# FP4 weight quantisation moved from the Vector engine in layer 1 to GpSimd in layer 0, with block scales still on the Vector engine

A Trainium2 kernel in raw Bass, reviewed for correctness before it was run.

## The reference

~~~python
import numpy as np
import jax
import jax.numpy as jnp
def _softmax(x, axis=-1):
    return jax.nn.softmax(x, axis=axis)
def _gelu(x):
    return jax.nn.gelu(x, approximate=True)
def _silu(x):
    return jax.nn.silu(x)
def _sigmoid(x):
    return jax.nn.sigmoid(x)
def _layernorm(x, axis=-1, eps=1e-05):
    m = jnp.mean(x, axis=axis, keepdims=True)
    v = jnp.var(x, axis=axis, keepdims=True)
    return (x - m) / jnp.sqrt(v + eps)
def _scatter_add(tgt, idx, src, axis=0):
    return tgt.at[idx].add(src)
def _segment_sum(src, seg, n):
    return jax.ops.segment_sum(src, seg, n)
kernel_name = 'mk_xattn_ffn_d2_seqx_r4_316195'
def setup_inputs(seed: int=0):
    np.random.seed(seed)
    _w = jnp.asarray
    def _rec_inputs():
        import jax
        import jax.numpy as jnp
        _rk = jax.random.key(seed)
        x = 7.22e-05 + 1 * jax.random.normal(jax.random.fold_in(_rk, 1), (16, 112, 256), jnp.float32)
        _lenS = 112 - jax.random.randint(jax.random.fold_in(_rk, 7), (16,), 0, max(1, 112 // 4) + 1, jnp.int32)
        _lenS2 = 375 - jax.random.randint(jax.random.fold_in(_rk, 8), (16,), 0, max(1, 375 // 4) + 1, jnp.int32)
        _ctx_1024P = jax.random.normal(jax.random.fold_in(_rk, 11), (16, 16, 256), jnp.float32)
        _ctx_1024c = jax.random.dirichlet(jax.random.fold_in(_rk, 511), 0.3 * jnp.ones((16,), jnp.float32), (16, 375))
        _ctx_1024t = jnp.einsum('bsk,bkd->bsd', _ctx_1024c, _ctx_1024P)
        _ctx_1024t = _ctx_1024t * jax.lax.rsqrt(jnp.mean(jnp.square(_ctx_1024t)) + 1e-12) * 0.953939
        ctx_1024 = 4.13588e-05 + 0.999923 * (_ctx_1024t + 0.3 * jax.random.normal(jax.random.fold_in(_rk, 611), (16, 375, 256), jnp.float32))
        return (x, ctx_1024)
    x, ctx_1024 = _rec_inputs()
    def _L0_xattn_setup():
        import jax, jax.numpy as jnp
        import numpy as np
        HIDDEN = 256
        HEADS = 16
        HEAD_DIM = HIDDEN // HEADS
        key = jax.random.key(seed)
        ks = jax.random.split(key, 11)
        B, N, M, C = (4, 512, 512, HIDDEN)
        s = 1.0 / np.sqrt(C)
        return {'query': jax.random.normal(ks[0], (B, N, C), jnp.float32), 'key': jax.random.normal(ks[1], (B, M, C), jnp.float32), 'value': jax.random.normal(ks[2], (B, M, C), jnp.float32), 'Wq': jax.random.normal(ks[3], (C, C), jnp.float32) * s, 'bq': jnp.zeros((C,), jnp.float32), 'Wk': jax.random.normal(ks[4], (C, C), jnp.float32) * s, 'bk': jnp.zeros((C,), jnp.float32), 'Wv': jax.random.normal(ks[5], (C, C), jnp.float32) * s, 'bv': jnp.zeros((C,), jnp.float32), 'Wo': jax.random.normal(ks[6], (C, C), jnp.float32) * s, 'bo': jnp.zeros((C,), jnp.float32)}
    _L0_xattn_all = _L0_xattn_setup()
    _L0_xattn_in = {k: v for k, v in _L0_xattn_all.items() if k in ('Wq', 'bq', 'Wk', 'bk', 'Wv', 'bv', 'Wo', 'bo')}
    del _L0_xattn_all
    def _L0_ffn_setup():
        import jax, jax.numpy as jnp
        import numpy as np
        B, S, H = (2, 512, 256)
        I = 128
        E_R, E_Z = (32, 8)
        E_T = E_R + E_Z
        K = 6
        SCALE = 2.5
        W_INIT = 0.02
        key = jax.random.key(seed)
        k0, k1, k2, k3 = jax.random.split(key, 4)
        return {'hidden_states': jax.random.normal(k0, (B, S, H), jnp.float32), 'classifier_weight': jax.random.normal(k1, (E_T, H), jnp.float32) * W_INIT, 'e_score_correction_bias': jnp.zeros((E_T,), jnp.float32), 'gate_up_proj': jax.random.normal(k2, (E_T, 2 * I, H), jnp.float32) * W_INIT, 'down_proj': jax.random.normal(k3, (E_R, H, I), jnp.float32) * W_INIT}
    _L0_ffn_all = _L0_ffn_setup()
    _L0_ffn_in = {k: v for k, v in _L0_ffn_all.items() if k in ('classifier_weight', 'e_score_correction_bias', 'gate_up_proj', 'down_proj')}
    del _L0_ffn_all
    def _L1_xattn_setup():
        import jax, jax.numpy as jnp
        import numpy as np
        DIM = 256
        N_HEADS = 16
        HEAD_DIM = DIM // N_HEADS
        SCALE = HEAD_DIM ** (-0.5)
        B, S = (4, 512)
        def _split_heads(t):
            Bc, Sc, _ = t.shape
            return t.reshape(Bc, Sc, N_HEADS, HEAD_DIM).transpose(0, 2, 1, 3)
        key = jax.random.key(seed)
        ks = jax.random.split(key, 12)
        w = lambda k, shp: jax.random.normal(k, shp, dtype=jnp.float32) * 0.02
        return {'x0': jax.random.normal(ks[0], (B, S, DIM), dtype=jnp.float32), 'x1': jax.random.normal(ks[1], (B, S, DIM), dtype=jnp.float32), 'x2': jax.random.normal(ks[2], (B, S, DIM), dtype=jnp.float32), 'Wq': w(ks[3], (DIM, DIM)), 'bq': w(ks[4], (DIM,)), 'Wk': w(ks[5], (DIM, DIM)), 'bk': w(ks[6], (DIM,)), 'Wv': w(ks[7], (DIM, DIM)), 'bv': w(ks[8], (DIM,)), 'Wp': w(ks[9], (DIM, DIM)), 'bp': w(ks[10], (DIM,))}
    _L1_xattn_all = _L1_xattn_setup()
    _L1_xattn_in = {k: v for k, v in _L1_xattn_all.items() if k in ('Wq', 'bq', 'Wk', 'bk', 'Wv', 'bv', 'Wp', 'bp')}
    del _L1_xattn_all
    def _L1_ffn_setup():
        import jax, jax.numpy as jnp
        import numpy as np
        BLOCK = 16
        _GRID = jnp.array([0.0, 0.5, 1.0, 1.5, 2.0, 3.0, 4.0, 6.0], dtype=jnp.float32)
        _MID = jnp.array([0.25, 0.75, 1.25, 1.75, 2.5, 3.5, 5.0], dtype=jnp.float32)
        def fp4_quant_dequant(x):
            shape = x.shape
            xb = x.reshape(shape[:-1] + (shape[-1] // BLOCK, BLOCK))
            scale = jnp.max(jnp.abs(xb), axis=-1, keepdims=True) / 6.0
            scale = jnp.maximum(scale, jnp.float32(1e-12))
            xn = xb / scale
            idx = jnp.searchsorted(_MID, jnp.abs(xn))
            q = _GRID[idx] * jnp.sign(xn) * scale
            return q.reshape(shape)
        def fp4_linear(x, w):
            xq = fp4_quant_dequant(x)
            wq = fp4_quant_dequant(w)
            return jnp.einsum('bsk,nk->bsn', xq, wq)
        key = jax.random.key(seed)
        k1, k2, k3, k4 = jax.random.split(key, 4)
        H, I = (256, 704)
        x = jax.random.normal(k1, (4, 1024, H), dtype=jnp.float32)
        w_gate = jax.random.normal(k2, (I, H), dtype=jnp.float32) * 0.02
        w_up = jax.random.normal(k3, (I, H), dtype=jnp.float32) * 0.02
        w_down = jax.random.normal(k4, (H, I), dtype=jnp.float32) * 0.02
        return {'x': x, 'w_gate': w_gate, 'w_up': w_up, 'w_down': w_down}
    _L1_ffn_all = _L1_ffn_setup()
    _L1_ffn_in = {k: v for k, v in _L1_ffn_all.items() if k in ('w_gate', 'w_up', 'w_down')}
    del _L1_ffn_all
    return {'x': x, 'ctx_1024': ctx_1024, 'L0_xattn_Wq': _L0_xattn_in['Wq'], 'L0_xattn_bq': _L0_xattn_in['bq'], 'L0_xattn_Wk': _L0_xattn_in['Wk'], 'L0_xattn_bk': _L0_xattn_in['bk'], 'L0_xattn_Wv': _L0_xattn_in['Wv'], 'L0_xattn_bv': _L0_xattn_in['bv'], 'L0_xattn_Wo': _L0_xattn_in['Wo'], 'L0_xattn_bo': _L0_xattn_in['bo'], 'L0_ffn_classifier_weight': _L0_ffn_in['classifier_weight'], 'L0_ffn_e_score_correction_bias': _L0_ffn_in['e_score_correction_bias'], 'L0_ffn_gate_up_proj': _L0_ffn_in['gate_up_proj'], 'L0_ffn_down_proj': _L0_ffn_in['down_proj'], 'L1_xattn_Wq': _L1_xattn_in['Wq'], 'L1_xattn_bq': _L1_xattn_in['bq'], 'L1_xattn_Wk': _L1_xattn_in['Wk'], 'L1_xattn_bk': _L1_xattn_in['bk'], 'L1_xattn_Wv': _L1_xattn_in['Wv'], 'L1_xattn_bv': _L1_xattn_in['bv'], 'L1_xattn_Wp': _L1_xattn_in['Wp'], 'L1_xattn_bp': _L1_xattn_in['bp'], 'L1_ffn_w_gate': _L1_ffn_in['w_gate'], 'L1_ffn_w_up': _L1_ffn_in['w_up'], 'L1_ffn_w_down': _L1_ffn_in['w_down']}
def reference(x, ctx_1024, L0_xattn_Wq, L0_xattn_bq, L0_xattn_Wk, L0_xattn_bk, L0_xattn_Wv, L0_xattn_bv, L0_xattn_Wo, L0_xattn_bo, L0_ffn_classifier_weight, L0_ffn_e_score_correction_bias, L0_ffn_gate_up_proj, L0_ffn_down_proj, L1_xattn_Wq, L1_xattn_bq, L1_xattn_Wk, L1_xattn_bk, L1_xattn_Wv, L1_xattn_bv, L1_xattn_Wp, L1_xattn_bp, L1_ffn_w_gate, L1_ffn_w_up, L1_ffn_w_down):
    import jax
    import jax.numpy as jnp
    def _L0_xattn_ref(query, key, value, Wq, bq, Wk, bk, Wv, bv, Wo, bo):
        import jax, jax.numpy as jnp
        import numpy as np
        HIDDEN = 256
        HEADS = 16
        HEAD_DIM = HIDDEN // HEADS
        B, N, C = query.shape
        M = key.shape[1]
        q = (query @ Wq.T + bq).reshape(B, N, HEADS, HEAD_DIM)
        k = (key @ Wk.T + bk).reshape(B, M, HEADS, HEAD_DIM)
        v = (value @ Wv.T + bv).reshape(B, M, HEADS, HEAD_DIM)
        attn = jnp.einsum('bnhd,bmhd->bnmh', q, k) / np.sqrt(HEAD_DIM)
        attn = jax.nn.softmax(attn, axis=2)
        out = jnp.einsum('bnmh,bmhd->bnhd', attn, v).reshape(B, N, C)
        return out @ Wo.T + bo
    def _L0_ffn_ref(hidden_states, classifier_weight, e_score_correction_bias, gate_up_proj, down_proj):
        import jax, jax.numpy as jnp
        import numpy as np
        B, S, H = (2, 512, 256)
        I = 128
        E_R, E_Z = (32, 8)
        E_T = E_R + E_Z
        K = 6
        SCALE = 2.5
        W_INIT = 0.02
        orig_shape = hidden_states.shape
        x = hidden_states.reshape(-1, H).astype(jnp.float32)
        T = x.shape[0]
        logits = x @ classifier_weight.T
        scores = jax.nn.softmax(logits, axis=-1)
        _, topk_idx = jax.lax.top_k(scores + e_score_correction_bias[None, :], K)
        topk_w = jnp.take_along_axis(scores, topk_idx, axis=1) * SCALE
        w_full = jnp.zeros((T, E_T), jnp.float32).at[jnp.arange(T)[:, None], topk_idx].add(topk_w)
        zero_w = w_full[:, E_R:].sum(axis=-1, keepdims=True)
        out0 = x * zero_w
        routed_w = w_full[:, :E_R].T
        def body(out, xs):
            Wgu, Wd, we = xs
            gate, up = jnp.split(x @ Wgu.T, 2, axis=-1)
            y = jax.nn.silu(gate) * up @ Wd.T
            return (out + we[:, None] * y, None)
        out, _ = jax.lax.scan(body, out0, (gate_up_proj[:E_R], down_proj, routed_w))
        return out.reshape(orig_shape).astype(hidden_states.dtype)
    def _L1_xattn_ref(x0, x1, x2, Wq, bq, Wk, bk, Wv, bv, Wp, bp):
        import jax, jax.numpy as jnp
        import numpy as np
        DIM = 256
        N_HEADS = 16
        HEAD_DIM = DIM // N_HEADS
        SCALE = HEAD_DIM ** (-0.5)
        B, S = (4, 512)
        def _split_heads(t):
            Bc, Sc, _ = t.shape
            return t.reshape(Bc, Sc, N_HEADS, HEAD_DIM).transpose(0, 2, 1, 3)
        q = _split_heads(x0 @ Wq.T + bq)
        k = _split_heads(x1 @ Wk.T + bk)
        v = _split_heads(x2 @ Wv.T + bv)
        dp = -SCALE * jnp.einsum('bhqd,bhkd->bhqk', q, k)
        attn = jax.nn.softmax(dp, axis=-1)
        out = jnp.einsum('bhqk,bhkd->bhqd', attn, v)
        out = out.transpose(0, 2, 1, 3).reshape(x0.shape[0], x0.shape[1], DIM)
        return out @ Wp.T + bp
    def _L1_ffn_ref(x, w_gate, w_up, w_down):
        import jax, jax.numpy as jnp
        import numpy as np
        BLOCK = 16
        _GRID = jnp.array([0.0, 0.5, 1.0, 1.5, 2.0, 3.0, 4.0, 6.0], dtype=jnp.float32)
        _MID = jnp.array([0.25, 0.75, 1.25, 1.75, 2.5, 3.5, 5.0], dtype=jnp.float32)
        def fp4_quant_dequant(x):
            shape = x.shape
            xb = x.reshape(shape[:-1] + (shape[-1] // BLOCK, BLOCK))
            scale = jnp.max(jnp.abs(xb), axis=-1, keepdims=True) / 6.0
            scale = jnp.maximum(scale, jnp.float32(1e-12))
            xn = xb / scale
            idx = jnp.searchsorted(_MID, jnp.abs(xn))
            q = _GRID[idx] * jnp.sign(xn) * scale
            return q.reshape(shape)
        def fp4_linear(x, w):
            xq = fp4_quant_dequant(x)
            wq = fp4_quant_dequant(w)
            return jnp.einsum('bsk,nk->bsn', xq, wq)
        gate = fp4_linear(x, w_gate)
        y = fp4_linear(x, w_up)
        h = jax.nn.silu(gate) * y
        return fp4_linear(h, w_down)
    x = x + _L0_xattn_ref(_layernorm(x, axis=-1), ctx_1024, ctx_1024, L0_xattn_Wq, L0_xattn_bq, L0_xattn_Wk, L0_xattn_bk, L0_xattn_Wv, L0_xattn_bv, L0_xattn_Wo, L0_xattn_bo)
    x = x + _L0_ffn_ref(_layernorm(x, axis=-1), L0_ffn_classifier_weight, L0_ffn_e_score_correction_bias, L0_ffn_gate_up_proj, L0_ffn_down_proj)
    x = x + _L1_xattn_ref(_layernorm(x, axis=-1), ctx_1024, ctx_1024, L1_xattn_Wq, L1_xattn_bq, L1_xattn_Wk, L1_xattn_bk, L1_xattn_Wv, L1_xattn_bv, L1_xattn_Wp, L1_xattn_bp)
    x = x + _L1_ffn_ref(_layernorm(x, axis=-1), L1_ffn_w_gate, L1_ffn_w_up, L1_ffn_w_down)
    return x
_drawn_inputs = setup_inputs
def setup_inputs(seed=0):
    import zlib
    import numpy as np
    out = dict(_drawn_inputs(seed))
    spreads = {'L0_xattn_bq': (0.0, 0.379),
     'L0_xattn_bk': (0.0, 2.0),
     'L0_xattn_bv': (0.0, 0.1),
     'L0_xattn_bo': (0.0, 0.1),
     'L0_ffn_e_score_correction_bias': (0.0, 0.1)}
    factors = {'L0_ffn_gate_up_proj': 8.0,
     'L0_ffn_down_proj': 8.0,
     'L1_xattn_Wq': 8.0,
     'L1_xattn_bq': 64.0,
     'L1_xattn_Wk': 8.0,
     'L1_xattn_bk': 64.0,
     'L1_xattn_bv': 23.546,
     'L1_xattn_bp': 3.341,
     'L1_ffn_w_gate': 4.946,
     'L1_ffn_w_up': 4.713,
     'L1_ffn_w_down': 4.69}
    for name, (base, spread) in spreads.items():
        noise = np.random.default_rng([zlib.crc32(name.encode()), seed]).standard_normal(out[name].shape)
        drawn = base * np.exp(spread * noise) if base else spread * noise
        out[name] = jnp.asarray(drawn.astype(out[name].dtype))
    for name, factor in factors.items():
        out[name] = (out[name] * factor).astype(out[name].dtype)
    return out
~~~

## The kernel before

This version passed the check below.

Parts that the change does not touch are left out, as marked.

~~~python
import numpy as np
import concourse.bass as bass
from concourse import mybir
from contextlib import ExitStack
F32 = mybir.dt.float32
F16 = mybir.dt.float16
U32 = mybir.dt.uint32
ALU = mybir.AluOpType
ACT = mybir.ActivationFunctionType
AX_X = mybir.AxisListType.X
B, S, D = 16, 112, 256
M = 375
KC = 125
NJ = M // KC
H, HD = 16, 16
C2 = D // 128
PAIRS = H // 2
GT, GI = 4, 4
ER, EZ, TOPK, EI = 32, 8, 6, 128
ET = ER + EZ
ESCALE = 2.5
CH = 8
CB = B // CH
CT = CB * S
FI = 704
FCH = [128] * 5 + [64]
NR = 4
NE = 4
PE_FIRST = "R R V V R V V R W R W R R R M"
PE_ORDER = "R R V C C V R C V C R V C R S C R C W C W R C R C T A A C C M O A A"
DVE_ORDER = "max max max max max max normalise max max split copy residual"
ACT_ORDER = "exp exp exp exp values exp exp exp exp last exp exp turned exp exp sums"
NW16 = 3 * 6 * D // 16 // B
EPS = 1e-5
PRED = 1.0 - 2.0 ** -22
MAGIC = 1.5 * 2.0 ** 22
TURNS = [(w, [(a, c, 128 * (a - a0)) for a in range(a0, a1)]) for w in (0, 1) for c in range(C2) for a0, a1 in ((0, 4), (4, 6))]
TURNS += [(2, [(a, c, 256 * (c - c0) + 128 * a) for c in range(c0, c1) for a in (0, 1)])
          for c0, c1 in ((0, 2), (2, 4), (4, 5), (5, 6))]
def wait_from(eng, sem, value):
    if not isinstance(value, int) or value > 0:
        eng.wait_ge(sem, value)
class Chain:
    def __init__(self, eng, sem):
        self.eng, self.sem, self.base, self.i, self.per, self.k = eng, sem, 0, None, 0, 0
    def enter(self, i, per):
        self.i, self.per, self.k = i, per, 0
    def leave(self, trips):
        assert self.k == self.per, f"{self.k} links in a pass, not {self.per}"
        self.base += trips * self.per
        self.i, self.k = None, 0
    def link(self, ins):
        ins.then_inc(self.sem, 1)
        self.k += 1
        if self.i is None:
            self.base += 1
            self.k = 0
# ... lines 58 to 68 left out
def build(nc, x, ctxT, attn, wc, ebias, powers, wgu, wdn, fg, fu, fd, out):
    ctx = ExitStack()
    with ctx:
        def sb(name, shape, dt=F32):
            return ctx.enter_context(nc.sbuf_tensor(name, shape, dt))
        def sem(name):
            return ctx.enter_context(nc.semaphore(name))
        kscr = nc.dram_tensor("kscr", (B, 2, D, M), F16, kind="Internal").ap()
        qscr = nc.dram_tensor("qscr", (B, 2, D, S), F16, kind="Internal").ap()
        X = sb("X", [S, B * D])
# ... lines 79 to 96 left out
        qsp = [sb(f"qsp{p}", [128, 2, C2, S], F16) for p in (0, 1)]
        Kp = sb("Kp", [128, NR * PAIRS * M], F16)
        Qz = sb("Qz", [128, NR * PAIRS * 2 * S], F16)
        Vx = [sb(f"Vx{p}", [128, NJ, H, 32]) for p in (0, 1)]
        Prs = sb("Pr", [128, 2, NJ, H, S])
# ... lines 102 to 108 left out
        On = sb("On", [128, C2, S])
        xT2 = sb("xT2", [128, C2, B * S])
        wc_sb = sb("wc_sb", [128, C2, ET])
        eb_sb = sb("eb_sb", [128, ET])
        W = sb("W", [128, B * ET])
        r8 = sb("r8", [128, B * 8])
        top, rsum, above, zw, zb = (sb(n, [128, B]) for n in ("top", "rsum", "above", "zw", "zb"))
        wgu_sb = [sb(f"wgu{p}", [128, C2, 2 * EI]) for p in range(NE)]
        wdn_sb = [sb(f"wdn{p}", [128, D]) for p in range(NE)]
        pow_sb = sb("pow_sb", [1, ER // 2])
        onecol = sb("onecol", [128, 1])
        used = sb("used", [128, ER])
        used1 = sb("used1", [1, ER])
        words = sb("words", [1, 2])
        iw = sb("iw", [1, 2], U32)
        mask = sb("mask", [1, 1], U32)
        fq = sb("fq", [128, 3 * 6 * D])
        amw, scw, rcw = (sb(n, [128, NW16]) for n in ("amw", "scw", "rcw"))
        NX, NH = D // 16, FI // 16
        amx, amh, rcx, rch = (sb(n, [128, k]) for n, k in (("amx", NX), ("amh", NH), ("rcx", NX), ("rch", NH)))
        scx, sch = ([sb(f"{n}{p}", [128, k]) for p in (0, 1)] for n, k in (("scx", NX), ("sch", NH)))
        spare = Pr[0][:, :, :, :].rearrange("r j h q -> r (j h q)")
        probs, biased, gt, eq, cu, c2 = (spare[0:S, B * ET * n:B * ET * (n + 1)].rearrange("q (b e) -> q b e", e=ET)
                                         for n in range(6))
        spare1 = Pr[1][:, :, :, :].rearrange("r j h q -> r (j h q)")
        hfirst, hrest = ([spare1[:, CT * (2 * n + p):CT * (2 * n + p + 1)] for p in (0, 1)] for n in (0, 1))
        sg, hf, qh = (spare1[:, FI * n:FI * (n + 1)] for n in range(3))
        xq = spare1[:, 3 * FI:3 * FI + D]
        xqT = spare1[:, 3 * FI + D:3 * FI + D + C2 * S].rearrange("p (c q) -> p c q", c=C2)
        hT = spare1[:, 3 * FI + D + C2 * S:3 * FI + D + (C2 + 6) * S].rearrange("p (c q) -> p c q", c=6)
        kfull = [spare1[:, CH * CT + C2 * M * n:CH * CT + C2 * M * (n + 1)].rearrange("p (c m) -> p c m", c=C2)
                 for n in (0, 1)]
        at = 3 * FI + D + (C2 + 6) * S
        qrh, qch = (spare1[:, at + FI * n:at + FI * (n + 1)] for n in range(2))
        at += 2 * FI
        qrx, qcx = (spare1[:, at + D * n:at + D * (n + 1)] for n in range(2))
        fgT, fuT = (spare[:, C2 * FI * n:C2 * FI * (n + 1)].rearrange("p (c o) -> p c o", c=C2) for n in (0, 1))
        fdT = spare[:, 2 * C2 * FI:2 * C2 * FI + 6 * D].rearrange("p (c o) -> p c o", c=6)
        qrw, qcw = (xT2[:, n, 0:16 * NW16] for n in (0, 1))
        ps = ctx.enter_context(nc.psum_tensor("ps", [128, 8, 512], F32))
        psf = ps[:, :, :].rearrange("p k n -> p (k n)")
        LG0, LGW = 2 * 512, 64
        first_weights_loaded = sem("first_weights_loaded")
        x_loaded = sem("x_loaded")
        weights_loaded = sem("weights_loaded")
        ident_ready = sem("ident_ready")
        constants_set = sem("constants_set")
        dve_link = sem("dve_link")
        bias_added = sem("bias_added")
        stats_ready = sem("stats_ready")
        padding_set = sem("padding_set")
        experts_done = sem("experts_done")
        ctx_loaded = [sem(f"ctx_loaded{p}") for p in (0, 1)]
        x_normalised = sem("x_normalised")
# ... lines 163 to 200 left out
        down_weights_loaded = [sem(f"down_weights_loaded{p}") for p in range(NE)]
        used_by_token = sem("used_by_token")
        used_by_chunks = sem("used_by_chunks")
        mask_ready = sem("mask_ready")
        first_gate_up_ready = sem("first_gate_up_ready")
        first_silu_ready = sem("first_silu_ready")
        first_gated = sem("first_gated")
        first_down_ready = sem("first_down_ready")
        first_added = sem("first_added")
        rest_gate_up_ready = sem("rest_gate_up_ready")
        rest_silu_ready = sem("rest_silu_ready")
        rest_gated = sem("rest_gated")
        rest_down_ready = sem("rest_down_ready")
        rest_added = sem("rest_added")
        ffn_weights_loaded = sem("ffn_weights_loaded")
        weights_quantised = sem("weights_quantised")
        weights_turned = sem("weights_turned")
        weights_copied = sem("weights_copied")
        h_gated = sem("h_gated")
        xq_ready = sem("xq_ready")
        xq_is_turned = sem("xq_is_turned")
        xqT_copied = sem("xqT_copied")
        x_scales_ready = sem("x_scales_ready")
        x_divided = sem("x_divided")
        x_rounded = sem("x_rounded")
        h_scales_ready = sem("h_scales_ready")
        h_divided = sem("h_divided")
        h_rounded = sem("h_rounded")
        ffn_gate_ready = sem("ffn_gate_ready")
        ffn_up_ready = sem("ffn_up_ready")
        ffn_silu_ready = sem("ffn_silu_ready")
# ... lines 232 to 244 left out
        def load_mask(eng):
            eng.wait_ge(mask_ready, 1)
            word = eng.value_load(mask[0:1, 0:1])
            return lambda e: word >> e & 1
        @block.sync
        def _(sp):
            for par in (0, 1):
                sp.sem_inc(split_stored[par], 16)
            def load_ctx(b, par):
                sp.dma_start(ctx_sb[par][:, :, :],
                             ctxT[bass.ds(b, 1)].rearrange("b (c p) m -> p (b c) m", p=128)).then_inc(ctx_loaded[par], 16)
            def weight(dst, src, done):
                sp.dma_start(dst[:, :, :], src.rearrange("(c p) o -> p c o", p=128)).then_inc(done, 16)
# ... lines 258 to 276 left out
            for n, w in enumerate((fg, fu)):
                sp.dma_start(fq[:, 6 * D * n:6 * D * n + 5 * D].rearrange("p (t d) -> p t d", d=D),
                             w[0:640, :].rearrange("(t p) d -> p t d", p=128)).then_inc(ffn_weights_loaded, 16)
                sp.dma_start(fq[0:64, 6 * D * n + 5 * D:6 * D * (n + 1)], w[640:704, :]).then_inc(ffn_weights_loaded, 16)
            sp.dma_start(fq[:, 12 * D:12 * D + 2 * FI].rearrange("p (t d) -> p t d", d=FI),
                         fd.rearrange("(t p) d -> p t d", p=128)).then_inc(ffn_weights_loaded, 16)
# ... lines 283 to 292 left out
            for l in (0, 1):
# ... lines 294 to 296 left out
                def load_kq(b):
                    k0, q0 = b % NR * PAIRS * M, b % NR * PAIRS * 2 * S
                    for s in range(3):
                        kd = kscr[b, kslot(s)].rearrange("(p r) m -> r p m", r=32)
                        sp.dma_start(Kp[32 * s:32 * s + 32, k0:k0 + PAIRS * M].rearrange(
                            "r (p m) -> r p m", p=PAIRS), kd).then_inc(kq_loaded[b % NR], 16)
                        for a in (0, 1):
                            qd = qscr[b, qslot(s)].rearrange("(p a r) m -> a r p m", a=2, r=HD)[a]
                            r0 = 32 * s + HD * a
                            sp.dma_start(Qz[r0:r0 + HD, q0:q0 + PAIRS * 2 * S].rearrange(
                                "r (p a q) -> r p a q", p=PAIRS, a=2)[:, :, a, :], qd).then_inc(kq_loaded[b % NR], 16)
                def flatten(b):
                    sp.wait_ge(maxima_copied, B * l + b + 1)
# ... lines 310 to 381 left out
            with sp.Fori(0, B) as i:
                sp.wait_ge(ffn_added, i + 1)
                sp.dma_start(out[bass.ds(i, 1)].rearrange("b q d -> q (b d)"), X[:, bass.ds(i * D, D)]).then_inc(out_stored, 16)
            sp.wait_ge(out_stored, 16 * B)
        @block.gpsimd
        def _(pool):
            nc.gpsimd.memset(onecol[:, :], 1.0).then_inc(constants_set, 1)
            nc.gpsimd.memset(warm[:, :], 0.0).then_inc(constants_set, 1)
            nc.gpsimd.memset(ident[:, :], 0.0).then_inc(ident_ready, 1)
            nc.gpsimd.memset(ident16[:, :], 0.0).then_inc(ident_ready, 1)
            pool.wait_ge(ident_ready, 2)
            for m in (ident, ident16):
                nc.gpsimd.affine_select(out=m[:, :], in_=m[:, :], compare_op=ALU.not_equal, fill=1.0, base=0,
                                        pattern=[[-1, 128]], channel_multiplier=1).then_inc(ident_ready, 1)
            for p in (0, 1):
                nc.gpsimd.memset(Vx[p][:, :, :, :], 1.0).then_inc(padding_set, 1)
            nc.gpsimd.memset(Qz[:, :], 0.0).then_inc(padding_set, 1)
            pool.wait_ge(padding_set, 3)
            nc.gpsimd.memset(Kp[96:128, :], 1.0).then_inc(padding_set, 1)
            pool.wait_ge(padding_set, 4)
            nc.gpsimd.memset(fq[64:128, 5 * D:6 * D], 0.0).then_inc(padding_set, 1)
            nc.gpsimd.memset(fq[64:128, 11 * D:12 * D], 0.0).then_inc(padding_set, 1)
            pool.wait_ge(padding_set, 6)
            nc.gpsimd.memset(fq[:, 12 * D + 2 * FI:18 * D], 0.0).then_inc(padding_set, 1)
            def add_bias(l):
                pool.wait_ge(x_normalised, B * l + B)
                with pool.Fori(0, B) as i:
                    xb = X[:, bass.ds(i * D, D)]
                    nc.gpsimd.tensor_tensor(xb, xb, bo_sb[l][0:S, :], ALU.add).then_inc(bias_added, 1)
            pool.wait_ge(weights_loaded, NW)
            add_bias(0)
            with pool.Fori(0, B // 2) as i:
                for par in (0, 1):
                    pool.wait_ge(keys_high_ready, i * 2 + (B + par + 2))
                    nc.gpsimd.tensor_tensor(ksp[par][:, 1, :, :], kfull[par], ksp[par][:, 0, :, :],
                                            ALU.subtract).then_inc(keys_low_ready, 1)
            add_bias(1)
            G = nc.gpsimd
            def over(dst, src, factor, nb, done):
                blk = lambda t: t[0:S, 0:16 * nb].rearrange("p (b e) -> p b e", e=16)
                G.tensor_tensor(blk(dst), blk(src), factor[0:S, :].rearrange("p (b o) -> p b o", o=1).broadcast_to(
                    [S, nb, 16]), ALU.mult).then_inc(done, 1)
            def x_over(i):
                pool.wait_ge(x_scales_ready, i + 1)
                wait_from(pool, xq_ready, i)
                over(qrx, xn[0], rcx, NX, x_divided)
            def x_back(i, par):
                pool.wait_ge(x_rounded, i + 1)
                wait_from(pool, xq_is_turned, i)
                over(xq, qrx, scx[par], NX, xq_ready)
            def h_over(i):
                pool.wait_ge(h_scales_ready, i + 1)
                wait_from(pool, hq_ready, i)
                over(qrh, hf, rch, NH, h_divided)
            def h_back(i, par):
                pool.wait_ge(h_rounded, i + 1)
                wait_from(pool, hq_is_turned, i)
                over(qh, qrh, sch[par], NH, hq_ready)
            def ffn_batch(i, par, left=3):
# ... lines 441 to 451 left out
            ffn_batch(0, 0)
            with pool.Fori(0, (B - 4) // 2) as i:
                ffn_batch(i * 2 + 1, 1)
                ffn_batch(i * 2 + 2, 0)
# ... lines 456 to 459 left out
        def _(pe):
# ... lines 461 to 474 left out
            for l in (0, 1):
# ... lines 476 to 518 left out
                def score_rows(g, p):
                    if g * PAIRS + p >= 2:
                        pe.wait_ge(row_maximum_taken, g * PAIRS + p - 1)
                    if p == 1 and g > 0:
                        pe.wait_ge(maxima_copied, g)
# ... lines 524 to 623 left out
                if l == 0:
# ... lines 625 to 656 left out
                    pe.wait_ge(experts_xT_copied, B + 2)
                    mm(ps[0:1, 2, 0:ER], onecol[0:S, :], used[0:S, :], start=True, stop=True).then_inc(used_by_chunks, 1)
                    with pe.Fori(0, 2) as i:
                        for par in (0, 1):
# ... lines 661 to 667 left out
                    def gate_up(e, c, bank, done):
                        for half_ in (0, 1):
                            for q in range(C2):
                                last = mm(ps[:, bank, half_ * CT:(half_ + 1) * CT],
                                          wgu_sb[e % NE][:, q, EI * half_:EI * half_ + EI],
                                          xT2[:, q, c * CT:(c + 1) * CT], start=(q == 0), stop=(q == C2 - 1))
                        last.then_inc(done, 1)
                    def down(e, h, bank, done):
                        for v in range(CB):
                            last = mm(ps[0:S, bank, v * D:(v + 1) * D], h[:, v * S:(v + 1) * S], wdn_sb[e % NE][:, :],
                                      start=True, stop=True)
                        last.then_inc(done, 1)
                    def first_gate_up(e):
# ... lines 681 to 699 left out
                    first_gate_up(0)
                    pe.wait_ge(keys_high_ready, 2 * B + 1)
                    for e in range(ER):
                        with pe.If(in_rest(e)):
                            for c in range(1, CH):
                                rest_gate_up(e, c)
                                if c == 1:
                                    first_down(e)
                                else:
                                    rest_down(e, c - 1)
                            first_gate_up(e + 1)
                            rest_down(e, CH - 1)
                        with pe.Else():
                            first_gate_up(e + 1)
                            first_down(e)
            pe.wait_ge(weights_quantised, 9 * B)
            for k, (w, pieces) in enumerate(TURNS):
                if k >= 2:
                    pe.wait_ge(weights_copied, k - 1)
                for a, c, col in pieces:
                    if w < 2:
                        src, r, n = fq[0:FCH[a], (6 * w + a) * D + 128 * c:(6 * w + a) * D + 128 * c + 128], 128, FCH[a]
                    else:
                        at = 12 * D + a * FI + 128 * c
                        src, r, n = fq[:, at:at + FCH[c]], FCH[c], 128
                    last = nc.tensor.transpose(ps[0:r, k % 2, col:col + n], src, ident[0:n, 0:n])
                last.then_inc(weights_turned, 1)
            pe.wait_ge(weights_copied, len(TURNS))
            def turn_xq(i):
                pe.wait_ge(xq_ready, i + 1)
                for c in range(C2):
# ... lines 731 to 777 left out
        def _(act):
            A = nc.scalar.activation
# ... lines 780 to 790 left out
            for l in (0, 1):
# ... lines 792 to 850 left out
                for b in range(B):
                    g, units = g0 + b, iter(range(NJ * GT))
                    for step in ACT_ORDER.split():
                        if step == "exp":
                            exps(g, next(units))
                        elif step == "values" and b < B - 1:
                            values_out(g + 1)
                        elif step == "last" and b < B - 1:
                            last_values_out(g + 1)
                        elif step == "turned" and b > 0:
                            values_turned(g - 1)
                        elif step == "sums":
                            sums_out(g)
                values_turned(g0 + B - 1)
                if l == 0:
                    for par in (0, 1):
                        keys_high(1, B + par, 0, par)
                    with act.Fori(0, B // 2) as i:
                        for par in (0, 1):
                            n = i * 2 + (par + 1)
                            act.wait_ge(router_x_turned, n + 2)
                            act.wait_ge(logits_ready, n)
                            A(xT[par][:, :, :].rearrange("p c q -> p (c q)"), ps[:, par, 0:C2 * S], ACT.Copy).then_inc(router_xT_copied, 1)
                            for c in range(C2):
                                last = A(xT2[:, c, bass.ds((i * 2 + par) * S, S)], ps[:, par, c * S:(c + 1) * S], ACT.Copy)
                            last.then_inc(experts_xT_copied, 1)
                    act.wait_ge(logits_shifted, 1)
                    A(probs, probs, ACT.Exp).then_inc(router_exps_ready, 1)
                    with act.Fori(0, 5) as i:
                        for par in (0, 1):
                            keys_high(1, i * 2 + (B + par + 2), i + 1, par)
# ... lines 882 to 897 left out
                    for e in range(ER):
# ... lines 899 to 901 left out
                        first_silu(e + 1)
            for k, (w, pieces) in enumerate(TURNS):
                act.wait_ge(weights_turned, k + 1)
                a, c, _ = pieces[0]
                if w < 2:
                    n = sum(FCH[a] for a, _, _ in pieces)
                    A((fgT, fuT)[w][:, c, 128 * a:128 * a + n], ps[:, k % 2, 0:n], ACT.Copy).then_inc(weights_copied, 1)
                else:
# ... lines 910 to 936 left out
        def _(dve):
            V = nc.vector
# ... lines 939 to 941 left out
            def norms(have_stats):
# ... lines 943 to 946 left out
                for b in range(B):
                    last = V.bn_aggr(mv[0:S, 2 * b:2 * b + 2], stats[0:S, 6 * b:6 * b + 6])
                ch.link(last)
                mva = mv[0:S, :].rearrange("p (b e) -> p b e", e=2)
                ch.link(V.tensor_scalar(var[0:S, :], mva[:, :, 1], EPS, None, ALU.add))
                ch.link(V.tensor_scalar(nt[0:S, :].bitcast(U32), var[0:S, :].bitcast(U32), 1, None, ALU.logical_shift_right))
                ch.link(V.tensor_scalar(rstd[0:S, :].bitcast(U32), nt[0:S, :].bitcast(U32), -1.0, float(0x5F3759DF),
                                        ALU.mult, ALU.add))
                for _ in range(3):
                    ch.link(V.scalar_tensor_tensor(nt[0:S, :], rstd[0:S, :], -0.5, rstd[0:S, :], ALU.mult, ALU.mult))
                    ch.link(V.tensor_tensor(nt[0:S, :], nt[0:S, :], var[0:S, :], ALU.mult))
                    ch.link(V.scalar_tensor_tensor(rstd[0:S, :], nt[0:S, :], 1.5, rstd[0:S, :], ALU.add, ALU.mult))
            def layer_norm(b, dst):
                return V.tensor_scalar(dst[0:S, :], X[:, bass.ds(b * D, D)], mv[0:S, bass.ds(b * 2, 1)],
                                       rstd[0:S, bass.ds(b, 1)], ALU.subtract, ALU.mult)
            def quantise_weights(b, k):
                n, w0 = 16 * NW16, fq[:, bass.ds(b * (16 * NW16), 16 * NW16)]
                blk = lambda t: t.rearrange("p (b e) -> p b e", e=16)
                spread = lambda t: t[:, :].rearrange("p (b o) -> p b o", o=1).broadcast_to([128, NW16, 16])
                wait_from(dve, weights_quantised, b * 9 + k)
                if k == 0:
                    last = V.tensor_reduce(amw[:, :], blk(w0), AX_X, ALU.max, apply_absolute_value=True)
                elif k == 1:
                    last = V.tensor_scalar(scw[:, :], amw[:, :], 1.0 / 6.0, 1e-12, ALU.mult, ALU.max)
                elif k == 2:
                    last = V.reciprocal(rcw[:, :], scw[:, :])
                elif k == 3:
                    last = V.tensor_tensor(blk(qrw), blk(w0), spread(rcw), ALU.mult)
                elif k < 8:
                    last = fp4_step(128, qrw, qcw, n, k - 4)
                else:
                    last = V.tensor_tensor(blk(w0), blk(qrw), spread(scw), ALU.mult)
                last.then_inc(weights_quantised, 1)
            def fp4_step(p, r, c, n, k):
                if k == 0:
                    return V.tensor_scalar(c[0:p, 0:n].bitcast(U32), r[0:p, 0:n].bitcast(U32), 0x7F800000, None,
                                           ALU.bitwise_and)
                if k == 1:
                    return V.tensor_scalar(c[0:p, 0:n], c[0:p, 0:n], 1.0, MAGIC, ALU.max, ALU.mult)
                if k == 2:
                    return V.scalar_tensor_tensor(r[0:p, 0:n], r[0:p, 0:n], PRED, c[0:p, 0:n], ALU.mult, ALU.add)
                return V.tensor_tensor(r[0:p, 0:n], r[0:p, 0:n], c[0:p, 0:n], ALU.subtract)
            dve.wait_ge(x_loaded, 16)
            for l in (0, 1):
                g0 = B * l
                norms(False)
                def split_low(g, par):
                    if l == 0:
                        dve.wait_ge(keys_high_ready, g + 2)
                        for m in range(C2):
                            last = V.scalar_tensor_tensor(ksp[par][:, 1, m, :], ps[:, 2 * par + m, 0:M],
                                                          bqk[l][:, 2 + m:3 + m], ksp[par][:, 0, m, :],
                                                          ALU.add, ALU.subtract)
                        last.then_inc(keys_low_ready, 1)
                    dve.wait_ge(queries_high_ready, g + 2)
                    for m in range(C2):
                        last = V.scalar_tensor_tensor(qsp[par][:, 1, m, :], ps[:, 4 + par, m * S:(m + 1) * S],
                                                      bqk[l][:, m:m + 1], qsp[par][:, 0, m, :], ALU.add, ALU.subtract)
                    last.then_inc(queries_low_ready, 1)
                for b in (0, 1):
# ... lines 1007 to 1021 left out
                if l == 0:
                    dve.wait_ge(weights_loaded, NW)
                red = ALU.max if l == 0 else ALU.min
                def row_maximum(g, p):
                    dve.wait_ge(row_scores_ready, g * PAIRS + p + 1)
                    V.tensor_reduce(ext[0:S, 2 * p:2 * p + 2], ps[0:S, 2 * (p % 2):2 * (p % 2) + 2, 0:M],
                                    AX_X, red).then_inc(row_maximum_taken, 1)
                def split_maxima(g):
                    dve.wait_ge(row_maximum_taken, (g + 1) * PAIRS)
                    ch.link(V.tensor_scalar(mm16[0:S, 0:H], ext[0:S, :], -1.0, None, ALU.mult))
                    V.scalar_tensor_tensor(mm16[0:S, H:2 * H], ext[0:S, :], -1.0, mm16[0:S, 0:H],
                                           ALU.mult, ALU.subtract).then_inc(maxima_split, 1)
                def copy_maxima(g):
                    dve.wait_ge(maxima_turned, g + 1)
                    if g > 0:
                        dve.wait_ge(maxima_flattened, 32 * g)
                    V.tensor_copy(mT[0:2 * H, :], ps[0:2 * H, 3, 400:400 + S // 2].bitcast(F16)).then_inc(maxima_copied, 1)
                def normalise(g):
                    dve.wait_ge(sums_turned, g + 1)
                    sums = ps[0:S, 6, :].rearrange("q (h e) -> q h e", e=32)
                    ch.link(V.reciprocal(den[0:S, :], sums[:, :, HD]))
                    V.tensor_tensor(Oq[0:S, :].rearrange("q (h d) -> q h d", d=HD), sums[:, :, 0:HD],
                                    den[0:S, :].rearrange("q (h o) -> q h o", o=1).broadcast_to([S, H, HD]),
                                    ALU.mult).then_inc(values_normalised, 1)
                def residual(g, b):
                    dve.wait_ge(bias_added, g + 1)
                    dve.wait_ge(out_projected, g + 1)
                    xb = X[:, b * D:(b + 1) * D]
                    V.tensor_tensor(xb, xb, ps[0:S, 7, 0:D], ALU.add).then_inc(residual_added, 1)
                    dve.wait_ge(residual_added, g + 1)
                    V.bn_stats(stats[0:S, b * 6:b * 6 + 6], xb).then_inc(stats_ready, 1)
                if l == 1:
                    dve.wait_ge(ffn_weights_loaded, 16 * 5)
                    dve.wait_ge(padding_set, 7)
                for p in range(PAIRS):
                    row_maximum(g0, p)
                split_maxima(g0)
                copy_maxima(g0)
                for b in range(B):
                    g, pairs, pieces = g0 + b, iter(range(PAIRS)), iter(range(9))
                    for step in DVE_ORDER.split():
                        if step == "max" and b < B - 1:
                            row_maximum(g + 1, next(pairs))
                        elif step == "split" and b < B - 1:
                            split_maxima(g + 1)
                        elif step == "copy" and b < B - 1:
                            copy_maxima(g + 1)
                        elif step == "normalise" and b > 0:
                            normalise(g - 1)
                        elif step == "residual" and b > 0:
                            residual(g - 1, b - 1)
                        if l == 1 and step == "max":
                            quantise_weights(b, next(pieces))
                    if l == 1:
                        quantise_weights(b, next(pieces))
                normalise(g0 + B - 1)
                residual(g0 + B - 1, B - 1)
                dve.wait_ge(stats_ready, g0 + B)
                if l == 0:
                    norms(True)
                    with dve.Fori(0, B // 2) as i:
                        for par in (0, 1):
                            dve.wait_ge(router_x_turned, i * 2 + (par + 1))
                            layer_norm(i * 2 + par, xn[par]).then_inc(router_x_normalised, 1)
                    dve.wait_ge(logits_ready, B + 2)
                    spread = lambda t: t.rearrange("q (b o) -> q b o", o=1).broadcast_to([S, B, ET])
                    lg = psf[0:S, LG0:LG0 + B * LGW].rearrange("q (b e) -> q b e", e=LGW)[:, :, 0:ET]
                    ch.link(V.tensor_reduce(top[0:S, :], lg, AX_X, ALU.max))
                    V.tensor_tensor(probs, lg, spread(top[0:S, :]), ALU.subtract).then_inc(logits_shifted, 1)
                    dve.wait_ge(router_exps_ready, 1)
                    ch.link(V.tensor_reduce(rsum[0:S, :], probs, AX_X, ALU.add))
                    ch.link(V.reciprocal(rsum[0:S, :], rsum[0:S, :]))
                    ch.link(V.tensor_tensor(probs, probs, spread(rsum[0:S, :]), ALU.mult))
                    ch.link(V.tensor_tensor(biased, probs, eb_sb[0:S, :].rearrange("q (o e) -> q o e", o=1).broadcast_to(
                        [S, B, ET]), ALU.add))
                    for b in range(B):
                        last = V.max(r8[0:S, 8 * b:8 * b + 8], biased[:, b, :])
                    ch.link(last)
                    least = r8[0:S, :].rearrange("q (b k) -> q b k", k=8)[:, :, TOPK - 1:TOPK].broadcast_to([S, B, ET])
                    ch.link(V.tensor_tensor(gt, biased, least, ALU.is_gt))
                    V.tensor_reduce(above[0:S, :], gt, AX_X, ALU.add)
                    ch.link(V.tensor_tensor(eq, biased, least, ALU.is_equal))
                    src, step = eq, 1
                    while step < ET:
                        dst = (cu, c2)[(step.bit_length() - 1) % 2]
                        V.tensor_copy(dst[:, :, 0:step], src[:, :, 0:step])
                        ch.link(V.tensor_tensor(dst[:, :, step:ET], src[:, :, step:ET], src[:, :, 0:ET - step], ALU.add))
                        src, step = dst, 2 * step
                    dst = c2 if src is cu else cu
                    ch.link(V.tensor_tensor(dst, src, spread(above[0:S, :]), ALU.add))
                    ch.link(V.scalar_tensor_tensor(eq, dst, float(TOPK), eq, ALU.is_le, ALU.mult))
                    ch.link(V.tensor_tensor(gt, gt, eq, ALU.add))
                    w3 = W[0:S, :].rearrange("q (b e) -> q b e", e=ET)
                    V.scalar_tensor_tensor(w3, probs, ESCALE, gt, ALU.mult, ALU.mult).then_inc(tokens_routed, 1)
                    dve.wait_ge(tokens_routed, 1)
                    ch.link(V.tensor_reduce(used[0:S, :], W[0:S, CB * ET:].rearrange("q (b e) -> q e b", e=ET)[:, 0:ER, :],
                                            AX_X, ALU.max))
                    V.tensor_scalar(used[0:S, :], used[0:S, :], 0.0, None, ALU.is_gt).then_inc(used_by_token, 1)
                    dve.wait_ge(used_by_chunks, 1)
                    ch.link(V.tensor_scalar(used1[:, :], ps[0:1, 2, 0:ER], 0.0, None, ALU.is_gt))
# ... lines 1122 to 1130 left out
                    def gate(h, bank, done):
                        V.tensor_tensor(h, h, ps[:, bank, CT:2 * CT], ALU.mult).then_inc(done, 1)
                    def add(e, c, bank, done):
                        for v in range(CB):
                            b = CB * c + v
# ... lines 1136 to 1198 left out
            def gate_h(i, par):
                dve.wait_ge(ffn_silu_ready, i + 1)
                dve.wait_ge(ffn_up_ready, i + 1)
                V.tensor_tensor(hf[0:S, :].rearrange("p (a b) -> p a b", a=2),
                                sg[0:S, :].rearrange("p (a b) -> p a b", a=2), ps[0:S, 2:4, 0:FI // 2],
                                ALU.mult).then_inc(h_gated, 1)
                dve.wait_ge(h_gated, i + 1)
                scales(S, hf, amh, sch[par], rch, NH).then_inc(h_scales_ready, 1)
# ... lines 1207 to 1217 left out
            def ffn_sum(i):
                dve.wait_ge(ffn_down_ready, i + 1)
                xb = X[:, bass.ds(i * D, D)]
                V.tensor_tensor(xb, xb, ps[0:S, 7, 0:D], ALU.add).then_inc(ffn_added, 1)
            norms(True)
            x_scales(0, 0)
# ... lines 1224 to 1238 left out
def kernel(**inputs):
# ... lines 1240 to 1243 left out
    def give(name, a):
        a = np.ascontiguousarray(a)
        arrays[name] = a
        return nc.dram_tensor(name, a.shape, mybir.dt.from_np(a.dtype), kind="ExternalInput").ap()
# ... lines 1248 to 1262 left out
    out = nc.dram_tensor("out", (B, S, D), F32, kind="ExternalOutput").ap()
# ... lines 1264 to 1267 left out
~~~

## The change

The FFN weights in `fq` are fp4-quantised in 16 slices of 288 columns while layer 0's attention runs, where GpSimd has little else to do. The Vector engine computes only the block maxima, scales and reciprocals, as three small "q" steps per batch. GpSimd divides, rounds and rescales each slice. The power-of-two rounding unit comes from comparing the squared value with 4 and 16 instead of masking exponent bits. Double-buffered `scw` and `rcw` let the two engines overlap, and the scratch borrows the still idle `xT2`.

~~~diff
--- before.py
+++ after.py
@@ -27,9 +27,9 @@
 NR = 4
 NE = 4
 PE_FIRST = "R R V V R V V R W R W R R R M"
 PE_ORDER = "R R V C C V R C V C R V C R S C R C W C W R C R C T A A C C M O A A"
-DVE_ORDER = "max max max max max max normalise max max split copy residual"
+DVE_ORDER = "max q max q max q max max max normalise max max split copy residual"
 ACT_ORDER = "exp exp exp exp values exp exp exp exp last exp exp turned exp exp sums"
 NW16 = 3 * 6 * D // 16 // B
 EPS = 1e-5
 PRED = 1.0 - 2.0 ** -22
@@ -122,9 +122,10 @@
         words = sb("words", [1, 2])
         iw = sb("iw", [1, 2], U32)
         mask = sb("mask", [1, 1], U32)
         fq = sb("fq", [128, 3 * 6 * D])
-        amw, scw, rcw = (sb(n, [128, NW16]) for n in ("amw", "scw", "rcw"))
+        amw = sb("amw", [128, NW16])
+        scw, rcw = ([sb(f"{n}{p}", [128, NW16]) for p in (0, 1)] for n in ("scw", "rcw"))
         NX, NH = D // 16, FI // 16
         amx, amh, rcx, rch = (sb(n, [128, k]) for n, k in (("amx", NX), ("amh", NH), ("rcx", NX), ("rch", NH)))
         scx, sch = ([sb(f"{n}{p}", [128, k]) for p in (0, 1)] for n, k in (("scx", NX), ("sch", NH)))
         spare = Pr[0][:, :, :, :].rearrange("r j h q -> r (j h q)")
@@ -143,9 +144,9 @@
         at += 2 * FI
         qrx, qcx = (spare1[:, at + D * n:at + D * (n + 1)] for n in range(2))
         fgT, fuT = (spare[:, C2 * FI * n:C2 * FI * (n + 1)].rearrange("p (c o) -> p c o", c=C2) for n in (0, 1))
         fdT = spare[:, 2 * C2 * FI:2 * C2 * FI + 6 * D].rearrange("p (c o) -> p c o", c=6)
-        qrw, qcw = (xT2[:, n, 0:16 * NW16] for n in (0, 1))
+        qrw, qcw, qtw = (xT2[:, 0, 16 * NW16 * n:16 * NW16 * (n + 1)] for n in range(3))
         ps = ctx.enter_context(nc.psum_tensor("ps", [128, 8, 512], F32))
         psf = ps[:, :, :].rearrange("p k n -> p (k n)")
         LG0, LGW = 2 * 512, 64
         first_weights_loaded = sem("first_weights_loaded")
@@ -212,8 +213,10 @@
         rest_gated = sem("rest_gated")
         rest_down_ready = sem("rest_down_ready")
         rest_added = sem("rest_added")
         ffn_weights_loaded = sem("ffn_weights_loaded")
+        weight_scales_ready = sem("weight_scales_ready")
+        pool_link = sem("pool_link")
         weights_quantised = sem("weights_quantised")
         weights_turned = sem("weights_turned")
         weights_copied = sem("weights_copied")
         h_gated = sem("h_gated")
@@ -409,8 +412,33 @@
                     xb = X[:, bass.ds(i * D, D)]
                     nc.gpsimd.tensor_tensor(xb, xb, bo_sb[l][0:S, :], ALU.add).then_inc(bias_added, 1)
             pool.wait_ge(weights_loaded, NW)
             add_bias(0)
+            def quantise_weights(b):
+                w0 = fq[:, 16 * NW16 * b:16 * NW16 * (b + 1)]
+                blocks = lambda t: t.rearrange("p (b e) -> p b e", e=16)
+                spread = lambda t: t[:, :].rearrange("p (b o) -> p b o", o=1).broadcast_to([128, NW16, 16])
+                P = nc.gpsimd
+                pool.wait_ge(weight_scales_ready, b + 1)
+                P.tensor_tensor(blocks(qrw), blocks(w0), spread(rcw[b % 2]), ALU.mult).then_inc(pool_link, 1)
+                pool.wait_ge(pool_link, 7 * b + 1)
+                P.tensor_tensor(qcw, qrw, qrw, ALU.mult).then_inc(pool_link, 1)
+                pool.wait_ge(pool_link, 7 * b + 2)
+                P.tensor_scalar(qtw, qcw, 4.0, 1.0, ALU.is_ge, ALU.add)
+                P.tensor_scalar(qcw, qcw, 16.0, 1.0, ALU.is_ge, ALU.add).then_inc(pool_link, 1)
+                pool.wait_ge(pool_link, 7 * b + 3)
+                P.tensor_tensor(qcw, qcw, qtw, ALU.mult).then_inc(pool_link, 1)
+                pool.wait_ge(pool_link, 7 * b + 4)
+                P.tensor_scalar(qrw, qrw, PRED, None, ALU.mult)
+                P.tensor_scalar(qcw, qcw, MAGIC, None, ALU.mult).then_inc(pool_link, 1)
+                pool.wait_ge(pool_link, 7 * b + 5)
+                P.tensor_tensor(qrw, qrw, qcw, ALU.add).then_inc(pool_link, 1)
+                pool.wait_ge(pool_link, 7 * b + 6)
+                P.tensor_tensor(qrw, qrw, qcw, ALU.subtract).then_inc(pool_link, 1)
+                pool.wait_ge(pool_link, 7 * b + 7)
+                P.tensor_tensor(blocks(w0), blocks(qrw), spread(scw[b % 2]), ALU.mult).then_inc(weights_quantised, 1)
+            for b in range(B):
+                quantise_weights(b)
             with pool.Fori(0, B // 2) as i:
                 for par in (0, 1):
                     pool.wait_ge(keys_high_ready, i * 2 + (B + par + 2))
                     nc.gpsimd.tensor_tensor(ksp[par][:, 1, :, :], kfull[par], ksp[par][:, 0, :, :],
@@ -711,9 +739,9 @@
                             rest_down(e, CH - 1)
                         with pe.Else():
                             first_gate_up(e + 1)
                             first_down(e)
-            pe.wait_ge(weights_quantised, 9 * B)
+            pe.wait_ge(weights_quantised, B)
             for k, (w, pieces) in enumerate(TURNS):
                 if k >= 2:
                     pe.wait_ge(weights_copied, k - 1)
                 for a, c, col in pieces:
@@ -862,8 +890,9 @@
                         elif step == "sums":
                             sums_out(g)
                 values_turned(g0 + B - 1)
                 if l == 0:
+                    act.wait_ge(weights_quantised, B)
                     for par in (0, 1):
                         keys_high(1, B + par, 0, par)
                     with act.Fori(0, B // 2) as i:
                         for par in (0, 1):
@@ -958,26 +987,19 @@
                     ch.link(V.scalar_tensor_tensor(rstd[0:S, :], nt[0:S, :], 1.5, rstd[0:S, :], ALU.add, ALU.mult))
             def layer_norm(b, dst):
                 return V.tensor_scalar(dst[0:S, :], X[:, bass.ds(b * D, D)], mv[0:S, bass.ds(b * 2, 1)],
                                        rstd[0:S, bass.ds(b, 1)], ALU.subtract, ALU.mult)
-            def quantise_weights(b, k):
-                n, w0 = 16 * NW16, fq[:, bass.ds(b * (16 * NW16), 16 * NW16)]
-                blk = lambda t: t.rearrange("p (b e) -> p b e", e=16)
-                spread = lambda t: t[:, :].rearrange("p (b o) -> p b o", o=1).broadcast_to([128, NW16, 16])
-                wait_from(dve, weights_quantised, b * 9 + k)
+            def scale_weights(b, k):
+                w0 = fq[:, 16 * NW16 * b:16 * NW16 * (b + 1)]
                 if k == 0:
-                    last = V.tensor_reduce(amw[:, :], blk(w0), AX_X, ALU.max, apply_absolute_value=True)
+                    ch.link(V.tensor_reduce(amw[:, :], w0.rearrange("p (b e) -> p b e", e=16), AX_X, ALU.max,
+                                            apply_absolute_value=True))
                 elif k == 1:
-                    last = V.tensor_scalar(scw[:, :], amw[:, :], 1.0 / 6.0, 1e-12, ALU.mult, ALU.max)
-                elif k == 2:
-                    last = V.reciprocal(rcw[:, :], scw[:, :])
-                elif k == 3:
-                    last = V.tensor_tensor(blk(qrw), blk(w0), spread(rcw), ALU.mult)
-                elif k < 8:
-                    last = fp4_step(128, qrw, qcw, n, k - 4)
+                    if b >= 2:
+                        dve.wait_ge(weights_quantised, b - 1)
+                    ch.link(V.tensor_scalar(scw[b % 2][:, :], amw[:, :], 1.0 / 6.0, 1e-12, ALU.mult, ALU.max))
                 else:
-                    last = V.tensor_tensor(blk(w0), blk(qrw), spread(scw), ALU.mult)
-                last.then_inc(weights_quantised, 1)
+                    V.reciprocal(rcw[b % 2][:, :], scw[b % 2][:, :]).then_inc(weight_scales_ready, 1)
             def fp4_step(p, r, c, n, k):
                 if k == 0:
                     return V.tensor_scalar(c[0:p, 0:n].bitcast(U32), r[0:p, 0:n].bitcast(U32), 0x7F800000, None,
                                            ALU.bitwise_and)
@@ -1049,17 +1071,17 @@
                     xb = X[:, b * D:(b + 1) * D]
                     V.tensor_tensor(xb, xb, ps[0:S, 7, 0:D], ALU.add).then_inc(residual_added, 1)
                     dve.wait_ge(residual_added, g + 1)
                     V.bn_stats(stats[0:S, b * 6:b * 6 + 6], xb).then_inc(stats_ready, 1)
-                if l == 1:
+                if l == 0:
                     dve.wait_ge(ffn_weights_loaded, 16 * 5)
                     dve.wait_ge(padding_set, 7)
                 for p in range(PAIRS):
                     row_maximum(g0, p)
                 split_maxima(g0)
                 copy_maxima(g0)
                 for b in range(B):
-                    g, pairs, pieces = g0 + b, iter(range(PAIRS)), iter(range(9))
+                    g, pairs, steps = g0 + b, iter(range(PAIRS)), iter(range(3))
                     for step in DVE_ORDER.split():
                         if step == "max" and b < B - 1:
                             row_maximum(g + 1, next(pairs))
                         elif step == "split" and b < B - 1:
@@ -1069,12 +1091,10 @@
                         elif step == "normalise" and b > 0:
                             normalise(g - 1)
                         elif step == "residual" and b > 0:
                             residual(g - 1, b - 1)
-                        if l == 1 and step == "max":
-                            quantise_weights(b, next(pieces))
-                    if l == 1:
-                        quantise_weights(b, next(pieces))
+                        elif step == "q" and l == 0:
+                            scale_weights(b, next(steps))
                 normalise(g0 + B - 1)
                 residual(g0 + B - 1, B - 1)
                 dve.wait_ge(stats_ready, g0 + B)
                 if l == 0:
~~~

## The check

The check is the build for the chip, then a run in the instruction-level simulator with its race detector on. The run must end, and the outputs must be finite and agree with the reference within bounds. The ways it can end:

A. it passes
B. a data race: two accesses to the same memory (SBUF, PSUM or DRAM) that nothing orders, a PSUM bank conflict among them
C. a semaphore race: a wait that different increments can meet, or an increment or clear that is not ordered with a wait and can change what the wait sees
D. deadlock or hang: instructions wait on each other for ever, whether the build finds the cycle, the simulator stops, or the run times out
E. NaN or inf turns up in an output or on the way
F. wrong values: finite, but they differ from the reference by more than the check allows
G. a read of memory that was never written or still holds another tile's data, or an access out of bounds
H. the build refuses the kernel: no space, an operand or instruction that the hardware rules do not allow, or a check of the builder such as low-precision accumulation
I. the chip stops the program with an error

## The review, before the run

**Same-engine reuse on GpSimd (least trusted).** Every read-after-write inside `quantise_weights` has a `pool_link` wait. Two write-after-read pairs rest on queue order alone.
- `P.tensor_scalar(qtw, qcw, 4.0, ...)` is followed at once by an in-place write of `qcw`.
- The last multiply of slice b reads `qrw`, and the first multiply of slice b+1 writes it. Slice b+1's scales only imply that slice b-1 has finished.

All these instructions cover the same 128 partitions. By the Trainium skill's "GPSIMD Engine Reference", core k serves the same 16 partitions of every instruction and starts the next after finishing its share. The earlier read therefore precedes the later write.

The unsignalled `qtw` write is covered by the same argument when `7 * b + 3` is met. The older `x_over` does wait on GpSimd's own `xq_ready` before it reuses `qrx`. A stricter detector would report B here.

**Counts.** `pool_link` gets seven increments per slice: divide, square, second compare, product, MAGIC multiply, add and subtract. The waits run from 7b+1 to 7b+7, ending at 112. `weights_quantised` now gets 16 increments, and both the PE and ACT wait for `B` = 16. Only GpSimd increments either one. `DVE_ORDER` still holds eight "max" and now three "q" steps, matching `iter(range(3))`. The "q" branch has no `b < B - 1` condition, so slice 15 is done.

**`scw`/`rcw`.** At b >= 2 the Vector engine waits for `weights_quantised >= b - 1`, so slice b-2 has finished reading the same parity. `scw` is linked before the reciprocal, and the reciprocal signals `weight_scales_ready`. `amw` is safe because its reader is linked.

**`fq`.** The five DMAs are issued before SP's layer loop. The Vector engine waits for 80 and for `padding_set` 7 before its first scale step, and GpSimd inherits that through `weight_scales_ready`. The slices cover 16 × 288 = 4608 columns exactly, padding included. Vector reads of slice b+1 and GpSimd writes of slice b are disjoint.

**`xT2` scratch.** 3 × 288 = 864 columns fit in 1792. The visible writer is ACT's router loop, now behind `act.wait_ge(weights_quantised, B)`. Each scratch region is written before it is read.

**Deadlock.** GpSimd finishes `add_bias(0)` before quantising, so `residual` is not starved. Quantising needs only Vector scales, and the Vector engine waits only for an older slice. ACT's new wait comes after its layer-0 attention work, so batch 15 can finish. The layer-1 `keys_low` loop starts afterwards, and ACT supplies its keys after the same wait. No cycle.

**Numerics.** `qtw` is 1 or 2 and the second factor is 1 or 2, giving 1, 2 or 4 for |r| below 2, in [2,4) and from 4. That equals the old max(exponent power, 1). MAGIC = 1.5·2^22 gives steps 0.5, 1 and 2. At r = 2 - 2^-23 the square rounds to 4 - 2^-21, still below 4. PRED is applied before the add as before, so ties go down. Zero padding stays zero.

**Build.** Shapes and broadcasts follow the existing `over` helper. Comparison in a GpSimd `tensor_scalar` is new here. The bitwise operation and `scalar_tensor_tensor` are not carried over to GpSimd. The added SBUF is 144 bytes per partition, and two semaphores are added. Hidden lines prevent exact totals.

Chances: A 0.70, B 0.15, C 0.02, D 0.03, E 0.01, F 0.02, G 0.01, H 0.05, I 0.01.

Forecast: A.

## The result

The version failed with a data race.

~~~text
RaceCondition: Single-core race (core 0)
WRITE(xT2) without proper synchronization with prior op READ(xT2) which is Pool instruction #60, but this WRITE is only synchronized with Pool instructions through #59.
Prior Instruction I-920 :  PL TensorTensor wait:S[pool_link]>=7 out=[dt.float32@fq_set:[[4608, 128], [1, 288]]] in=[dt.float32@xT2_set:[[3584, 128], [1, 288]], dt.float32@scw0_set:[[18, 128], [1, 18], [0, 16]]] op=AluOpType.mult  update:S[weights_quantised]++1
Current Instruction I-922 :  PL TensorTensor wait:S[weight_scales_ready]>=2 out=[dt.float32@xT2_set:[[3584, 128], [1, 288]]] in=[dt.float32@fq_set+288:[[4608, 128], [1, 288]], dt.float32@rcw1_set:[[18, 128], [1, 18], [0, 16]]] op=AluOpType.mult  update:S[pool_link]++1
~~~

## The repair

A later version passed the same check. Against the failing version:

~~~diff
--- before.py
+++ after.py
@@ -413,18 +413,20 @@
                     nc.gpsimd.tensor_tensor(xb, xb, bo_sb[l][0:S, :], ALU.add).then_inc(bias_added, 1)
             pool.wait_ge(weights_loaded, NW)
             add_bias(0)
             def quantise_weights(b):
                 w0 = fq[:, 16 * NW16 * b:16 * NW16 * (b + 1)]
                 blocks = lambda t: t.rearrange("p (b e) -> p b e", e=16)
                 spread = lambda t: t[:, :].rearrange("p (b o) -> p b o", o=1).broadcast_to([128, NW16, 16])
                 P = nc.gpsimd
                 pool.wait_ge(weight_scales_ready, b + 1)
+                if b > 0:
+                    pool.wait_ge(weights_quantised, b)
                 P.tensor_tensor(blocks(qrw), blocks(w0), spread(rcw[b % 2]), ALU.mult).then_inc(pool_link, 1)
                 pool.wait_ge(pool_link, 7 * b + 1)
                 P.tensor_tensor(qcw, qrw, qrw, ALU.mult).then_inc(pool_link, 1)
                 pool.wait_ge(pool_link, 7 * b + 2)
                 P.tensor_scalar(qtw, qcw, 4.0, 1.0, ALU.is_ge, ALU.add)
                 P.tensor_scalar(qcw, qcw, 16.0, 1.0, ALU.is_ge, ALU.add).then_inc(pool_link, 1)
                 pool.wait_ge(pool_link, 7 * b + 3)
                 P.tensor_tensor(qcw, qcw, qtw, ALU.mult).then_inc(pool_link, 1)
                 pool.wait_ge(pool_link, 7 * b + 4)
~~~

## Why

The fault lies at the boundary between two slices in the GpSimd `quantise_weights`. All 16 slices use one `qrw`. Slice b ends with

`P.tensor_tensor(blocks(w0), blocks(qrw), spread(scw[b % 2]), ALU.mult).then_inc(weights_quantised, 1)`

which reads `qrw`. Slice b+1 begins with

`P.tensor_tensor(blocks(qrw), blocks(w0), spread(rcw[b % 2]), ALU.mult).then_inc(pool_link, 1)`

which overwrites it. The only wait in between is `pool.wait_ge(weight_scales_ready, b + 1)`.

The operands in the message identify the trips. I-920 writes `fq_set` at offset 0, reads `scw0_set` and waits for `pool_link` at 7, so it is the last multiply of slice 0. I-922 reads `fq_set+288` and `rcw1_set` and waits for `weight_scales_ready` at 2, so it is the first multiply of slice 1. Both touch the same 288 columns at the start of `xT2`.

I-920's own wait, `pool_link` >= 7, is met by the seventh link of slice 0, the subtract. That fits "only synchronized with Pool instructions through #59": the work up to the subtract is known to be finished, and the multiply after it is not. That multiply's completion increments `weights_quantised`, and no printed GpSimd line waits on that semaphore.

The Vector engine does not supply the order either. In `scale_weights`, the wait `dve.wait_ge(weights_quantised, b - 1)` stands under `if b >= 2:`. Slice 1's scales therefore follow nothing from GpSimd's slices. From slice 2 on, the scales prove only that slice b-2 is finished, while slice b-1 is the one that must be. All 15 boundaries between the 16 slices are open in the code; the tool reported the first.

The repair adds `if b > 0:` and `pool.wait_ge(weights_quantised, b)` before the first multiply of a slice. The semaphore starts at zero and gets one increment per slice. The value b therefore means that slices 0 to b-1, including their last read of `qrw`, are complete. The condition only omits the wait for zero at slice 0.

No other line differs, so these two decide the result. They supply a real completion edge and do not hide the access from the checker. Whether hardware needed that edge is a separate question.

The other pair within a slice had nothing to do with it: `P.tensor_scalar(qtw, qcw, 4.0, 1.0, ALU.is_ge, ALU.add)` reads `qcw`, and the next instruction rewrites `qcw` in place with no wait between. It stays in the version that passed. Why the detector accepts that pair and refuses the one across slices is not settled by the evidence. Both are a read followed by a write of the same range on one engine.

A second `qrw`, alternated by slice parity, might also remove this report, since the scales of slice b already imply slice b-2. That is not run.

## On a chip

Probably no harm: the Trainium skill's "GPSIMD Engine Reference" says that each core serves the same 16 partitions of every instruction and starts the next one only after finishing its share. Both multiplies cover all 128 partitions over the same columns, so each core should have read its `qrw` before it overwrites it. This rests on that page and on the code's access patterns; no chip run is shown.

## The review in hindsight

The review named the exact pair: "The last multiply of slice b reads `qrw`, and the first multiply of slice b+1 writes it." It also saw that "Slice b+1's scales only imply that slice b-1 has finished." It then added "A stricter detector would report B here" and still forecast A.

The step that went wrong was closing the pair with "The earlier read therefore precedes the later write." That argues about the chip, while the check is a race detector, and no printed line showed that the detector accepts queue order on GpSimd.

The code pointed the other way. The review itself cited `x_over`, where GpSimd waits for its own `xq_ready` before it rewrites `qrx`. The deleted `wait_from(dve, weights_quantised, b * 9 + k)` at k = 0 held each slice until the previous slice's last multiply was done, and the new code has no equivalent.

The review also treated both write-after-read pairs as one case; the runs separate them, since the `qcw` pair remains in the version that passed.

## What to carry to other kernels

When a chain of steps with scratch moves to another engine, check the link from the last read of one trip to the first write of the next, as well as the links inside a trip. If the last step increments a different semaphore from the chain's, look for a wait that consumes that one before the scratch is reused. A handshake that runs two trips deep may cover double-buffered operands, but it does not by itself cover single-buffered scratch. An argument that hardware keeps an engine's order does not show that a race detector will accept it.
